# A change to a kernel

A Trainium2 kernel in raw Bass. Each change is traced through the code before it is run; then its result is given, and at the end why.

## The inputs

From the reference program:

~~~python
kernel_name = 'mk_adaln_ffn_d2_seqx_r8_b0f2a8'
~~~

The reference program's inputs, by name, type and shape:

~~~text
x: float32 [128, 32, 512]
itok_B_0_15: int32 [128]
itok_B_0_30: int32 [128]
L0_cond_weights: float32 [16, 32, 32]
L0_ffn_W_base: float32 [512, 512]
L0_ffn_b_base: float32 [512]
L0_ffn_enc0: float32 [32, 512]
L0_ffn_enc1: float32 [8, 512]
L0_ffn_coefs0: float32 [3, 512, 32]
L0_ffn_coefs1: float32 [3, 512, 8]
L0_ffn_mask0: bool [3, 512, 32]
L0_ffn_mask1: bool [3, 512, 8]
L1_cond_weights: float32 [32, 32, 32]
L1_ffn_kernel: bool [512, 512]
L1_ffn_scale: float32 []
~~~

## The kernel

This version passes the check below.

~~~python
from contextlib import ExitStack
import numpy as np
import concourse.bass as bass
from concourse import mybir
from concourse.bass import IndirectOffsetOnAxis
P = 128
SAMPLES, C, T = 128, 32, 512
PER_TILE = P // C
TILES = SAMPLES // PER_TILE
CHUNKS = T // P
KINDS0, KINDS1 = 16, 32
EXPERTS, R0, R1 = 3, 32, 8
R = R0 + R1
HALF = T // 2 + 1
SCALING = 16.0 / 32.0
LAYERS = 2
RING = 3
FIRST_MIX = 2
MIDDLE = TILES - 2
def fourier_basis():
    t = np.arange(HALF, dtype=np.float64)
    f = np.empty((T, HALF), np.float64)
    f[0] = 1.0 / np.sqrt(T)
    for k in range(1, (T - 1) // 2 + 1):
        angle = 2.0 * np.pi * ((k * t) % T) / T
        f[2 * k - 1] = np.sqrt(2.0 / T) * np.cos(angle)
        f[2 * k] = np.sqrt(2.0 / T) * np.sin(angle)
        f[2 * k, t * 2 % T == 0] = 0.0
    f[T - 1] = np.where(t % 2 == 0, 1.0, -1.0) / np.sqrt(T)
    return np.ascontiguousarray(f.reshape(P, CHUNKS // 2, 2, HALF).transpose(2, 0, 1, 3).astype(np.float32))
def build(nc, x, kind0, kind1, mix0, w_base, b_base, enc0, enc1, coefs0, coefs1, mask0, mask1,
          mix1, sign_bits, scale, basis, out):
    f32, f32r, u8 = mybir.dt.float32, mybir.dt.float32r, mybir.dt.uint8
    i32, u32 = mybir.dt.int32, mybir.dt.uint32
    ALU, ACT = mybir.AluOpType, mybir.ActivationFunctionType
    bf16 = mybir.dt.bfloat16
    x_tiles = x.rearrange("(n s) c t -> n (s c) t", s=PER_TILE)
    out_tiles = out.rearrange("(n s) c t -> n (s c) t", s=PER_TILE)
    mix_rows = [mix.rearrange("k c d -> (k c) d") for mix in (mix0, mix1)]
    ctx = ExitStack()
    with ctx:
        def sb(name, shape, dt):
            return ctx.enter_context(nc.sbuf_tensor(name, shape, dt))
        def bank(name):
            return ctx.enter_context(nc.psum_tensor(name, [P, T], f32))
        def sem(name):
            return ctx.enter_context(nc.semaphore(name))
        kinds = sb("kinds", [P, LAYERS, SAMPLES], i32)
        channel = sb("channel", [P, 1], i32)
        partition = sb("partition", [P, 1], i32)
        row_of = sb("row_of", [P, TILES, LAYERS], i32)
        row_now = sb("row_now", [P, RING, LAYERS], i32)
        gathered = sb("gathered", [P, RING, LAYERS, C], f32)
        blocks = sb("blocks", [P, RING, LAYERS, P], f32)
        idle = sb("idle", [P, T], bf16)
        w_sb = sb("w_sb", [P, CHUNKS, T], f32)
        basis_sb = sb("basis_sb", [P, 2, CHUNKS // 2, HALF], f32)
        coefs_sb = sb("coefs_sb", [P, EXPERTS, CHUNKS * R], f32)
        masks_sb = sb("masks_sb", [P, EXPERTS, CHUNKS * R], u8)
        masked = sb("masked", [P, EXPERTS, CHUNKS * R], f32)
        pair = sb("pair", [P, CHUNKS * R], f32)
        decode = sb("decode", [P, CHUNKS, P], f32)
        enc_sb = sb("enc_sb", [P, T], f32)
        odd_part = sb("odd_part", [P, HALF], f32)
        mirrored = sb("mirrored", [P, HALF], f32)
        constant2 = sb("constant2", [P, 1], f32)
        spectrum = sb("spectrum", [P, T], f32)
        bits_sb = sb("bits_sb", [P, CHUNKS, T], u8)
        a_high = sb("a_high", [P, CHUNKS, T], f32r)
        a_low = sb("a_low", [P, CHUNKS, T], f32r)
        b_sign = sb("b_sign", [P, CHUNKS, T], f32r)
        ident = sb("ident", [P, P], f32)
        bias = sb("bias", [P, T], f32)
        scale_sb = sb("scale_sb", [P, 1], f32)
        warm = sb("warm", [P, 1], f32)
        x_in = sb("x_in", [P, RING, T], f32)
        x1 = sb("x1", [P, RING, T], f32)
        y0_high = sb("y0_high", [P, T], f32r)
        y0_low = sb("y0_low", [P, T], f32r)
        y1_high = sb("y1_high", [P, T], f32r)
        y1_low = sb("y1_low", [P, T], f32r)
        y0_ps, y1_ps, f0_ps, f1_ps = bank("y0_ps"), bank("y1_ps"), bank("f0_ps"), bank("f1_ps")
        a_ps = [bank(f"a_ps{k}") for k in range(CHUNKS)]
        halves = [slice(half * T // 2, (half + 1) * T // 2) for half in range(2)]
        end_ps = [a_ps[half][:, 0:T // 2] for half in range(2)]
        odd_ps, even_ps = y1_ps[:, 0:HALF], f1_ps[:, 0:HALF]
        kinds_loaded, partition_ready, channel_ready, row_of_ready = sem("partition_ready"), sem("kinds_loaded"), sem("channel_ready"), sem("row_of_ready")
        blocks_zero, idle_zero = sem("blocks_zero"), sem("idle_zero")
        w_loaded = [sem(f"w_loaded{half}") for half in range(2)]
        basis_loaded = [sem(f"basis_loaded{parity}") for parity in range(2)]
        coefs_loaded, masks_loaded = sem("coefs_loaded"), sem("masks_loaded")
        enc_loaded, bits_loaded, bias_loaded, scale_loaded = (
            sem("enc_loaded"), sem("bits_loaded"), sem("bias_loaded"), sem("scale_loaded"))
        ident_zero, ident_ready = sem("ident_zero"), sem("ident_ready")
        masked_ready, pair_ready, decode_ready = sem("masked_ready"), sem("pair_ready"), sem("decode_ready")
        enc_zero, decode_zero = sem("enc_zero"), sem("decode_zero")
        odd_done, even_done, odd_ready = sem("odd_done"), sem("even_done"), sem("odd_ready")
        constant_ready, mirrored_ready, spectrum_ready = sem("constant_ready"), sem("mirrored_ready"), sem("spectrum_ready")
        a_done, a_high_ready, a_low_ready, b_ready = sem("a_done"), sem("a_high_ready"), sem("a_low_ready"), sem("b_ready")
        x_loaded = [sem(f"x_loaded{s}") for s in range(RING)]
        stored = [sem(f"stored{s}") for s in range(RING)]
        rows_gathered = [sem(f"rows_gathered{s}") for s in range(RING)]
        rows_named = sem("rows_named")
        expanded = sem("expanded")
        ended = sem("ended")
        biased = sem("biased")
        mixed0, y0_high_ready, y0_low_ready, fed0, x1_ready = (
            sem("mixed0"), sem("y0_high_ready"), sem("y0_low_ready"), sem("fed0"), sem("x1_ready"))
        mixed1, y1_high_ready, y1_low_ready, fed1, out_ready = (
            sem("mixed1"), sem("y1_high_ready"), sem("y1_low_ready"), sem("fed1"), sem("out_ready"))
        block = ctx.enter_context(nc.Block())
        def load_w(queue, half):
            part = slice(half * T // 2, (half + 1) * T // 2)
            queue.dma_start(w_sb[:, :, part], w_base.rearrange("(c p) d -> p c d", p=P)[:, :, part]).then_inc(w_loaded[half], 16)
        @block.sync
        def _(sp):
            sp.dma_start(kinds[:, 0, :], kind0.partition_broadcast(P)).then_inc(kinds_loaded, 16)
            load_w(sp, 0)
            sp.dma_start(coefs_sb[:, :, CHUNKS * R0:], coefs1.rearrange("e (p q) r -> p e (q r)", q=CHUNKS)).then_inc(coefs_loaded, 16)
            sp.dma_start(basis_sb[:, 1], basis[1]).then_inc(basis_loaded[1], 16)
            sp.wait_ge(enc_zero, 1)
            sp.dma_start(enc_sb[0:R0, :], enc0).then_inc(enc_loaded, 16)
            sp.dma_start(enc_sb[R0:R, :], enc1).then_inc(enc_loaded, 16)
            sp.dma_start(bias[:, :], b_base.partition_broadcast(P)).then_inc(bias_loaded, 16)
            sp.dma_start(x_in[:, 1, :], x_tiles[1]).then_inc(x_loaded[1], 16)
            sp.dma_start(bits_sb[:, :, :], sign_bits.rearrange("(c p) f -> p c f", p=P)).then_inc(bits_loaded, 16)
            sp.dma_start(scale_sb[:, :], scale.partition_broadcast(P)).then_inc(scale_loaded, 16)
            sp.dma_start(x_in[:, 2, :], x_tiles[2]).then_inc(x_loaded[2], 16)
            def load(tile, slot):
                sp.wait_ge(mixed0, tile - RING + 1)
                sp.wait_ge(biased, tile - RING + 1)
                sp.dma_start(x_in[:, slot, :], x_tiles[bass.ds(tile, 1)].rearrange("a p t -> (a p) t")
                             ).then_inc(x_loaded[slot], 16)
            def store(tile, slot):
                sp.wait_ge(out_ready, tile + 1)
                sp.dma_start(out_tiles[bass.ds(tile, 1)].rearrange("a p t -> (a p) t"), x1[:, slot, :]
                             ).then_inc(stored[slot], 16)
            looped = (TILES - RING) // RING * RING
            with sp.Fori(0, looped, RING) as base:
                for u in range(RING):
                    load(base + u + RING, u)
                    store(base + u, u)
            for tile in range(looped, TILES - 1):
                if tile + RING < TILES:
                    load(tile + RING, tile % RING)
                store(tile, tile % RING)
            for half, columns in enumerate(halves):
                sp.wait_ge(out_ready, TILES + half)
                sp.dma_start(out_tiles[TILES - 1][:, columns], x1[:, (TILES - 1) % RING, columns]).then_inc(ended, 16)
            for slot in range(RING):
                sp.wait_ge(stored[slot], 16 * len(range(slot, TILES - 1, RING)))
            sp.wait_ge(ended, 32)
        @block.gpsimd
        def _(pool):
            pool.dma_start(masks_sb[:, :, 0:CHUNKS * R0], mask0.rearrange("e (p q) r -> p e (q r)", q=CHUNKS)).then_inc(masks_loaded, 16)
            pool.dma_start(masks_sb[:, :, CHUNKS * R0:], mask1.rearrange("e (p q) r -> p e (q r)", q=CHUNKS)).then_inc(masks_loaded, 16)
            nc.gpsimd.iota(partition[:, :], pattern=[[0, 1]], base=0, channel_multiplier=1).then_inc(partition_ready, 1)
            nc.gpsimd.memset(ident[:, :], 0.0).then_inc(ident_zero, 1)
            pool.wait_ge(ident_zero, 1)
            nc.gpsimd.affine_select(out=ident[:, :], in_=ident[:, :], compare_op=ALU.not_equal, fill=1.0, base=0,
                                    pattern=[[-1, P]], channel_multiplier=1).then_inc(ident_ready, 1)
            nc.gpsimd.memset(enc_sb[:, :], 0.0).then_inc(enc_zero, 1)
            def gather(rows, slot):
                for layer in range(LAYERS):
                    nc.gpsimd.indirect_dma_start(gathered[:, slot, layer, :], None, mix_rows[layer],
                                                 IndirectOffsetOnAxis(rows[:, layer:layer + 1].bitcast(u32), 0)
                                                 ).then_inc(rows_gathered[slot], 16)
            def add_bias(slot, turn):
                pool.wait_ge(x_loaded[slot], 16 * turn + 16)
                nc.gpsimd.tensor_tensor(out=x1[:, slot, :], in0=x_in[:, slot, :], in1=bias[:, :],
                                        op=ALU.add).then_inc(biased, 1)
            def name_rows(tile, slot):
                nc.gpsimd.tensor_copy(row_now[:, slot, :], row_of[:, bass.ds(tile, 1), :].rearrange("p a l -> p (a l)")
                                      ).then_inc(rows_named, 1)
            def prepare(tile, slot, turn, recycled=True, more=True):
                if more:
                    pool.wait_ge(expanded, PER_TILE * (tile + 1))
                    name_rows(tile + RING, slot)
                    pool.wait_ge(rows_named, tile + 1)
                if recycled:
                    pool.wait_ge(stored[slot], 16 * turn)
                add_bias(slot, turn)
                if more:
                    gather(row_now[:, slot, :], slot)
            pool.wait_ge(row_of_ready, PER_TILE)
            gather(row_of[:, 0, :], 0)
            for slot in range(1, RING):
                gather(row_of[:, slot, :], slot)
            pool.wait_ge(bias_loaded, 16)
            for slot in range(RING):
                prepare(slot, slot, 0, recycled=False)
            with pool.Fori(1, TILES // RING - 1) as turn:
                for slot in range(RING):
                    prepare(turn * RING + slot, slot, turn)
            for tile in range((TILES // RING - 1) * RING, TILES):
                prepare(tile, tile % RING, tile // RING, more=(tile + RING < TILES))
        @block.scalar
        def _(act):
            act.dma_start(kinds[:, 1, :], kind1.partition_broadcast(P)).then_inc(kinds_loaded, 16)
            act.dma_start(coefs_sb[:, :, 0:CHUNKS * R0], coefs0.rearrange("e (p q) r -> p e (q r)", q=CHUNKS)).then_inc(coefs_loaded, 16)
            act.dma_start(basis_sb[:, 0], basis[0]).then_inc(basis_loaded[0], 16)
            act.dma_start(x_in[:, 0, :], x_tiles[0]).then_inc(x_loaded[0], 16)
            load_w(act, 1)
            act.wait_ge(idle_zero, 1)
            nc.scalar.activation(warm[:, :], idle[:, 0:1], ACT.Copy)
            def expand(slot, turn):
                act.wait_ge(rows_gathered[slot], 16 * LAYERS * (turn + 1))
                for j in range(PER_TILE):
                    part = slice(j * C, (j + 1) * C)
                    nc.scalar.activation(blocks[part, slot, :, part], gathered[part, slot, :, :], ACT.Copy).then_inc(expanded, 1)
            act.wait_ge(odd_done, 1)
            nc.scalar.activation(odd_part[:, :], odd_ps, ACT.Copy, scale=SCALING).then_inc(odd_ready, 1)
            act.wait_ge(blocks_zero, 1)
            expand(0, 0)
            def high0(count):
                act.wait_ge(mixed0, count)
                nc.scalar.activation(y0_high[:, :], y0_ps[:, :], ACT.Copy).then_inc(y0_high_ready, 1)
            def high1(count):
                act.wait_ge(mixed1, count)
                nc.scalar.activation(y1_high[:, :], y1_ps[:, :], ACT.Copy).then_inc(y1_high_ready, 1)
            for k in range(CHUNKS):
                if k == FIRST_MIX:
                    high0(1)
                act.wait_ge(a_done, k + 1)
                nc.scalar.activation(a_high[:, k, :], a_ps[k][:, :], ACT.Copy).then_inc(a_high_ready, 1)
            expand(1, 0)
            expand(2, 0)
            high0(2)
            with act.Fori(0, MIDDLE // RING - 1) as turn:
                for u in range(RING):
                    high1(turn * RING + u + 1)
                    expand(u, turn + 1)
                    high0(turn * RING + u + 3)
            for tile in range(MIDDLE - RING, MIDDLE):
                high1(tile + 1)
                if tile + RING < TILES:
                    expand(tile % RING, tile // RING + 1)
                high0(tile + 3)
            high1(TILES - 1)
            high1(TILES)
        @block.vector
        def _(dve):
            nc.vector.memset(idle[:, :], 0.0).then_inc(idle_zero, 1)
            nc.vector.memset(blocks[:, :, :, :], 0.0).then_inc(blocks_zero, 1)
            nc.vector.memset(decode[:, :, :], 0.0).then_inc(decode_zero, 1)
            dve.wait_ge(partition_ready, 1)
            nc.vector.tensor_scalar(channel[:, :], partition[:, :], C - 1, None, ALU.bitwise_and).then_inc(channel_ready, 1)
            dve.wait_ge(channel_ready, 1)
            dve.wait_ge(kinds_loaded, 16 * LAYERS)
            for j in range(PER_TILE):
                part = slice(j * C, (j + 1) * C)
                nc.vector.tensor_scalar(row_of[part, :, :].rearrange("p n l -> p l n"), kinds[part, :, j::PER_TILE], float(C), channel[part, :],
                                        ALU.mult, ALU.add).then_inc(row_of_ready, 1)
            dve.wait_ge(coefs_loaded, 32)
            dve.wait_ge(masks_loaded, 32)
            nc.vector.tensor_tensor(out=masked[:, :, :], in0=coefs_sb[:, :, :], in1=masks_sb[:, :, :], op=ALU.mult).then_inc(masked_ready, 1)
            dve.wait_ge(masked_ready, 1)
            nc.vector.tensor_tensor(out=pair[:, :], in0=masked[:, 0, :], in1=masked[:, 1, :], op=ALU.add).then_inc(pair_ready, 1)
            dve.wait_ge(pair_ready, 1)
            dve.wait_ge(decode_zero, 1)
            for first, rank, at in ((0, R0, 0), (CHUNKS * R0, R1, R0)):
                part = slice(first, first + CHUNKS * rank)
                nc.vector.tensor_tensor(out=decode[:, :, at:at + rank], in0=pair[:, part].rearrange("p (q r) -> p q r", r=rank),
                                        in1=masked[:, 2, part].rearrange("p (q r) -> p q r", r=rank), op=ALU.add).then_inc(decode_ready, 1)
            dve.wait_ge(odd_ready, 1)
            nc.vector.tensor_scalar(constant2[:, :], odd_part[:, 0:1], 2.0, None, ALU.mult).then_inc(constant_ready, 1)
            dve.wait_ge(constant_ready, 1)
            nc.vector.tensor_scalar(mirrored[:, :], odd_part[:, :], -1.0, constant2[:, :], ALU.mult, ALU.add).then_inc(mirrored_ready, 1)
            dve.wait_ge(mirrored_ready, 1)
            dve.wait_ge(even_done, 1)
            nc.vector.scalar_tensor_tensor(out=spectrum[:, 0:HALF], in0=even_ps, scalar=SCALING, in1=odd_part[:, :],
                                           op0=ALU.mult, op1=ALU.add).then_inc(spectrum_ready, 1)
            nc.vector.scalar_tensor_tensor(out=spectrum[:, T - 1:HALF - 1:-1], in0=even_ps[:, 1:HALF - 1], scalar=SCALING,
                                           in1=mirrored[:, 1:HALF - 1], op0=ALU.mult, op1=ALU.add).then_inc(spectrum_ready, 1)
            def low0(count):
                dve.wait_ge(y0_high_ready, count)
                nc.vector.tensor_tensor(out=y0_low[:, :], in0=y0_ps[:, :], in1=y0_high[:, :].bitcast(f32),
                                        op=ALU.subtract).then_inc(y0_low_ready, 1)
            def low1(count):
                dve.wait_ge(y1_high_ready, count)
                nc.vector.tensor_tensor(out=y1_low[:, :], in0=y1_ps[:, :], in1=y1_high[:, :].bitcast(f32),
                                        op=ALU.subtract).then_inc(y1_low_ready, 1)
            def residual0(slot, count):
                dve.wait_ge(biased, count)
                dve.wait_ge(fed0, count)
                nc.vector.tensor_tensor(out=x1[:, slot, :], in0=f0_ps[:, :], in1=x1[:, slot, :],
                                        op=ALU.add).then_inc(x1_ready, 1)
            def residual1(slot, count):
                dve.wait_ge(fed1, count)
                nc.vector.scalar_tensor_tensor(out=x1[:, slot, :], in0=f1_ps[:, :], scalar=scale_sb[:, 0:1],
                                               in1=x1[:, slot, :], op0=ALU.mult, op1=ALU.add).then_inc(out_ready, 1)
            for k in range(CHUNKS):
                if k == FIRST_MIX:
                    low0(1)
                dve.wait_ge(a_high_ready, k + 1)
                nc.vector.tensor_tensor(out=a_low[:, k, :], in0=a_ps[k][:, :], in1=a_high[:, k, :].bitcast(f32),
                                        op=ALU.subtract).then_inc(a_low_ready, 1)
            residual0(0, 1)
            dve.wait_ge(bits_loaded, 16)
            nc.vector.tensor_scalar(b_sign[:, :, :], bits_sb[:, :, :], 2.0, -1.0, ALU.mult, ALU.add).then_inc(b_ready, 1)
            low0(2)
            dve.wait_ge(scale_loaded, 16)
            with dve.Fori(1, 1 + MIDDLE, RING) as base:
                for u in range(RING):
                    low1(base + u)
                    residual0((1 + u) % RING, base + u + 1)
                    low0(base + u + 2)
                    residual1(u, base + u)
            low1(TILES - 1)
            residual0((TILES - 1) % RING, TILES)
            dve.wait_ge(fed1, TILES - 1)
            low1(TILES)
            residual1((TILES - 2) % RING, TILES - 1)
            for half, columns in enumerate(halves):
                dve.wait_ge(fed1, TILES + half)
                nc.vector.scalar_tensor_tensor(out=x1[:, (TILES - 1) % RING, columns], in0=end_ps[half], scalar=scale_sb[:, 0:1],
                                               in1=x1[:, (TILES - 1) % RING, columns], op0=ALU.mult, op1=ALU.add).then_inc(out_ready, 1)
        @block.tensor
        def _(pe):
            pe.wait_ge(idle_zero, 1)
            def warm_up(count):
                for _ in range(count):
                    nc.tensor.matmul(f0_ps[:, :], idle[:, 0:P], idle[:, :], start=True, stop=True)
            def turn_w(half):
                pe.wait_ge(w_loaded[half], 16)
                for k in (2 * half, 2 * half + 1):
                    for c in range(CHUNKS):
                        nc.tensor.matmul(a_ps[k][:, c * P:(c + 1) * P], w_sb[:, c, k * P:(k + 1) * P], ident[:, :],
                                         start=(c == 0), stop=False, is_transpose=True, skip_group_check=True)
            warm_up(10)
            pe.wait_ge(ident_ready, 1)
            turn_w(0)
            warm_up(2)
            pe.wait_ge(decode_ready, 2)
            for parity, to, done in ((0, odd_ps, odd_done), (1, even_ps, even_done)):
                pe.wait_ge(basis_loaded[parity], 16)
                for n in range(CHUNKS // 2):
                    last = nc.tensor.matmul(to, decode[:, 2 * n + parity, :], basis_sb[:, parity, n, :],
                                            start=(n == 0), stop=(n == CHUNKS // 2 - 1))
                last.then_inc(done, 1)
            def mix(to, of, slot, layer):
                for k in range(CHUNKS):
                    last = nc.tensor.matmul(to[:, k * P:(k + 1) * P], of[:, k * P:(k + 1) * P],
                                            blocks[:, slot, layer, :], start=True, stop=True)
                return last
            def mix0_tile(tile, slot, turn):
                pe.wait_ge(x_loaded[slot], 16 * turn + 16)
                pe.wait_ge(expanded, PER_TILE * (tile + 1))
                mix(y0_ps, x_in[:, slot, :], slot, 0).then_inc(mixed0, 1)
            def mix1_tile(tile, slot):
                pe.wait_ge(x1_ready, tile + 1)
                mix(y1_ps, x1[:, slot, :], slot, 1).then_inc(mixed1, 1)
            def feed0(count, first=False):
                pe.wait_ge(y0_high_ready, count)
                def high(k):
                    if first:
                        pe.wait_ge(a_low_ready, k + 1)
                    for a in (a_high, a_low):
                        last = nc.tensor.matmul(f0_ps[:, :], y0_high[:, k * P:(k + 1) * P], a[:, k, :],
                                                start=(k == 0 and a is a_high), stop=(k == CHUNKS - 1 and a is a_low))
                    return last
                for k in range(CHUNKS - 1):
                    high(k)
                pe.wait_ge(y0_low_ready, count)
                if first:
                    pe.wait_ge(a_high_ready, CHUNKS)
                for k in range(CHUNKS):
                    nc.tensor.matmul(f0_ps[:, :], y0_low[:, k * P:(k + 1) * P], a_high[:, k, :], start=False, stop=False)
                high(CHUNKS - 1).then_inc(fed0, 1)
            def feed1_high(count, to=f1_ps[:, :], columns=slice(0, T)):
                pe.wait_ge(y1_high_ready, count)
                for k in range(CHUNKS):
                    nc.tensor.matmul(to, y1_high[:, k * P:(k + 1) * P], b_sign[:, k, columns], start=(k == 0), stop=False)
            def feed1_low(count, to=f1_ps[:, :], columns=slice(0, T)):
                pe.wait_ge(y1_low_ready, count)
                for k in range(CHUNKS):
                    last = nc.tensor.matmul(to, y1_low[:, k * P:(k + 1) * P], b_sign[:, k, columns],
                                            start=False, stop=(k == CHUNKS - 1))
                last.then_inc(fed1, 1)
            turn_w(1)
            pe.wait_ge(enc_loaded, 32)
            pe.wait_ge(spectrum_ready, 2)
            for k in range(CHUNKS):
                if k == FIRST_MIX:
                    mix0_tile(0, 0, 0)
                nc.tensor.matmul(a_ps[k][:, :], enc_sb[:, k * P:(k + 1) * P], spectrum[:, :],
                                 start=False, stop=True, skip_group_check=True).then_inc(a_done, 1)
            feed0(1, first=True)
            mix0_tile(1, 1, 0)
            def step(tile, u, turn, first=False):
                mix1_tile(tile - 1, u % RING)
                feed0(tile + 1)
                mix0_tile(tile + 1, (u + 2) % RING, turn)
                if first:
                    pe.wait_ge(b_ready, 1)
                else:
                    pe.wait_ge(out_ready, tile - 1)
                feed1_high(tile)
                feed1_low(tile)
            for u in range(RING):
                step(1 + u, u, (2 + u) // RING, first=(u == 0))
            with pe.Fori(1, MIDDLE // RING) as turn:
                for u in range(RING):
                    step(turn * RING + 1 + u, u, turn + (2 + u) // RING)
            mix1_tile(TILES - 2, (TILES - 2) % RING)
            feed0(TILES)
            pe.wait_ge(out_ready, TILES - 2)
            feed1_high(TILES - 1)
            mix1_tile(TILES - 1, (TILES - 1) % RING)
            feed1_low(TILES - 1)
            for half in range(2):
                feed1_high(TILES, end_ps[half], halves[half])
            for half in range(2):
                feed1_low(TILES, end_ps[half], halves[half])
INPUTS = ["x", "itok_B_0_15", "itok_B_0_30", "L0_cond_weights", "L0_ffn_W_base", "L0_ffn_b_base", "L0_ffn_enc0",
          "L0_ffn_enc1", "L0_ffn_coefs0", "L0_ffn_coefs1", "L0_ffn_mask0", "L0_ffn_mask1", "L1_cond_weights",
          "L1_ffn_kernel", "L1_ffn_scale"]
def kernel(**inputs):
    import concourse.bacc as bacc
    from concourse.bass_utils import run_bass_kernel_spmd
    nc = bacc.Bacc("TRN2", target_bir_lowering=False, num_devices=1)
    arrays = {name: np.ascontiguousarray(inputs[name]) for name in INPUTS}
    arrays["fourier_basis"] = fourier_basis()
    args = [nc.dram_tensor(f"in_{name}", a.shape, mybir.dt.from_np(a.dtype), kind="ExternalInput").ap()
            for name, a in arrays.items()]
    out = nc.dram_tensor("out_x", (SAMPLES, C, T), mybir.dt.float32, kind="ExternalOutput").ap()
    build(nc, *args, out)
    result = run_bass_kernel_spmd(nc, [{f"in_{name}": a for name, a in arrays.items()}], core_ids=[0])
    return result.results[0]["out_x"]
~~~

## The check

Each version is built for the chip and then run in the instruction-level simulator with its race detector on. The run must end, and the outputs must be finite and agree with the reference within bounds. A version can fail by a data race, a semaphore race, a deadlock, NaN or inf, wrong values, a read of memory that it has not written, or a refusal by the build. The simulator fills memory that was never written with NaN and refuses most reads of bytes that still belong to an earlier tile.

## Change 1, to the kernel above

~~~diff
--- before.py
+++ after.py
@@ -15,7 +15,7 @@
 SCALING = 16.0 / 32.0
 LAYERS = 2
 RING = 3
-FIRST_MIX = 2
+FIRST_MIX = 3
 MIDDLE = TILES - 2
 def fourier_basis():
     t = np.arange(HALF, dtype=np.float64)
@@ -61,10 +61,13 @@
         pair = sb("pair", [P, CHUNKS * R], f32)
         decode = sb("decode", [P, CHUNKS, P], f32)
         enc_sb = sb("enc_sb", [P, T], f32)
+        enc_halves = sb("enc_halves", [P, T], f32r)
         odd_part = sb("odd_part", [P, HALF], f32)
         mirrored = sb("mirrored", [P, HALF], f32)
         constant2 = sb("constant2", [P, 1], f32)
         spectrum = sb("spectrum", [P, T], f32)
+        spectrum_high = sb("spectrum_high", [P, T], f32r)
+        spectrum_low = sb("spectrum_low", [P, T], f32r)
         bits_sb = sb("bits_sb", [P, CHUNKS, T], u8)
         a_high = sb("a_high", [P, CHUNKS, T], f32r)
         a_low = sb("a_low", [P, CHUNKS, T], f32r)
@@ -83,8 +86,10 @@
         a_ps = [bank(f"a_ps{k}") for k in range(CHUNKS)]
         halves = [slice(half * T // 2, (half + 1) * T // 2) for half in range(2)]
         end_ps = [a_ps[half][:, 0:T // 2] for half in range(2)]
+        mirror_halves = [slice(0, HALF), slice(HALF, T)]
         odd_ps, even_ps = y1_ps[:, 0:HALF], f1_ps[:, 0:HALF]
-        kinds_loaded, partition_ready, channel_ready, row_of_ready = sem("partition_ready"), sem("kinds_loaded"), sem("channel_ready"), sem("row_of_ready")
+        kinds_loaded, partition_ready, channel_ready, row_of_ready = (
+            sem("kinds_loaded"), sem("partition_ready"), sem("channel_ready"), sem("row_of_ready"))
         blocks_zero, idle_zero = sem("blocks_zero"), sem("idle_zero")
         w_loaded = [sem(f"w_loaded{half}") for half in range(2)]
         basis_loaded = [sem(f"basis_loaded{parity}") for parity in range(2)]
@@ -96,6 +101,8 @@
         enc_zero, decode_zero = sem("enc_zero"), sem("decode_zero")
         odd_done, even_done, odd_ready = sem("odd_done"), sem("even_done"), sem("odd_ready")
         constant_ready, mirrored_ready, spectrum_ready = sem("constant_ready"), sem("mirrored_ready"), sem("spectrum_ready")
+        enc_high_ready, enc_halves_ready = sem("enc_high_ready"), sem("enc_halves_ready")
+        spectrum_high_ready, spectrum_low_ready = sem("spectrum_high_ready"), sem("spectrum_low_ready")
         a_done, a_high_ready, a_low_ready, b_ready = sem("a_done"), sem("a_high_ready"), sem("a_low_ready"), sem("b_ready")
         x_loaded = [sem(f"x_loaded{s}") for s in range(RING)]
         stored = [sem(f"stored{s}") for s in range(RING)]
@@ -112,6 +119,9 @@
         def load_w(queue, half):
             part = slice(half * T // 2, (half + 1) * T // 2)
             queue.dma_start(w_sb[:, :, part], w_base.rearrange("(c p) d -> p c d", p=P)[:, :, part]).then_inc(w_loaded[half], 16)
+        def load_enc(queue, row):
+            queue.dma_start(enc_sb[row:row + R0, :], enc0).then_inc(enc_loaded, 16)
+            queue.dma_start(enc_sb[row + R0:row + R, :], enc1).then_inc(enc_loaded, 16)
         @block.sync
         def _(sp):
             sp.dma_start(kinds[:, 0, :], kind0.partition_broadcast(P)).then_inc(kinds_loaded, 16)
@@ -119,8 +129,7 @@
             sp.dma_start(coefs_sb[:, :, CHUNKS * R0:], coefs1.rearrange("e (p q) r -> p e (q r)", q=CHUNKS)).then_inc(coefs_loaded, 16)
             sp.dma_start(basis_sb[:, 1], basis[1]).then_inc(basis_loaded[1], 16)
             sp.wait_ge(enc_zero, 1)
-            sp.dma_start(enc_sb[0:R0, :], enc0).then_inc(enc_loaded, 16)
-            sp.dma_start(enc_sb[R0:R, :], enc1).then_inc(enc_loaded, 16)
+            load_enc(sp, 0)
             sp.dma_start(bias[:, :], b_base.partition_broadcast(P)).then_inc(bias_loaded, 16)
             sp.dma_start(x_in[:, 1, :], x_tiles[1]).then_inc(x_loaded[1], 16)
             sp.dma_start(bits_sb[:, :, :], sign_bits.rearrange("(c p) f -> p c f", p=P)).then_inc(bits_loaded, 16)
@@ -184,7 +193,11 @@
                     gather(row_now[:, slot, :], slot)
             pool.wait_ge(row_of_ready, PER_TILE)
             gather(row_of[:, 0, :], 0)
-            for slot in range(1, RING):
+            gather(row_of[:, 1, :], 1)
+            pool.wait_ge(enc_high_ready, 1)
+            nc.gpsimd.tensor_tensor(out=enc_halves[P // 2:P, :], in0=enc_sb[P // 2:P, :], in1=enc_halves[P // 2:P, :].bitcast(f32),
+                                    op=ALU.subtract).then_inc(enc_halves_ready, 1)
+            for slot in range(2, RING):
                 gather(row_of[:, slot, :], slot)
             pool.wait_ge(bias_loaded, 16)
             for slot in range(RING):
@@ -200,6 +213,8 @@
             act.dma_start(coefs_sb[:, :, 0:CHUNKS * R0], coefs0.rearrange("e (p q) r -> p e (q r)", q=CHUNKS)).then_inc(coefs_loaded, 16)
             act.dma_start(basis_sb[:, 0], basis[0]).then_inc(basis_loaded[0], 16)
             act.dma_start(x_in[:, 0, :], x_tiles[0]).then_inc(x_loaded[0], 16)
+            act.wait_ge(enc_zero, 1)
+            load_enc(act, P // 2)
             load_w(act, 1)
             act.wait_ge(idle_zero, 1)
             nc.scalar.activation(warm[:, :], idle[:, 0:1], ACT.Copy)
@@ -208,8 +223,13 @@
                 for j in range(PER_TILE):
                     part = slice(j * C, (j + 1) * C)
                     nc.scalar.activation(blocks[part, slot, :, part], gathered[part, slot, :, :], ACT.Copy).then_inc(expanded, 1)
+            act.wait_ge(enc_loaded, 64)
+            nc.scalar.activation(enc_halves[:, :], enc_sb[:, :], ACT.Copy).then_inc(enc_high_ready, 1)
             act.wait_ge(odd_done, 1)
             nc.scalar.activation(odd_part[:, :], odd_ps, ACT.Copy, scale=SCALING).then_inc(odd_ready, 1)
+            for n, columns in enumerate(mirror_halves):
+                act.wait_ge(spectrum_ready, n + 1)
+                nc.scalar.activation(spectrum_high[:, columns], spectrum[:, columns], ACT.Copy).then_inc(spectrum_high_ready, 1)
             act.wait_ge(blocks_zero, 1)
             expand(0, 0)
             def high0(count):
@@ -260,8 +280,11 @@
             dve.wait_ge(decode_zero, 1)
             for first, rank, at in ((0, R0, 0), (CHUNKS * R0, R1, R0)):
                 part = slice(first, first + CHUNKS * rank)
-                nc.vector.tensor_tensor(out=decode[:, :, at:at + rank], in0=pair[:, part].rearrange("p (q r) -> p q r", r=rank),
-                                        in1=masked[:, 2, part].rearrange("p (q r) -> p q r", r=rank), op=ALU.add).then_inc(decode_ready, 1)
+                for row in (0, P // 2):
+                    nc.vector.tensor_tensor(out=decode[:, :, row + at:row + at + rank],
+                                            in0=pair[:, part].rearrange("p (q r) -> p q r", r=rank),
+                                            in1=masked[:, 2, part].rearrange("p (q r) -> p q r", r=rank),
+                                            op=ALU.add).then_inc(decode_ready, 1)
             dve.wait_ge(odd_ready, 1)
             nc.vector.tensor_scalar(constant2[:, :], odd_part[:, 0:1], 2.0, None, ALU.mult).then_inc(constant_ready, 1)
             dve.wait_ge(constant_ready, 1)
@@ -289,6 +312,10 @@
                 dve.wait_ge(fed1, count)
                 nc.vector.scalar_tensor_tensor(out=x1[:, slot, :], in0=f1_ps[:, :], scalar=scale_sb[:, 0:1],
                                                in1=x1[:, slot, :], op0=ALU.mult, op1=ALU.add).then_inc(out_ready, 1)
+            for n, columns in enumerate(mirror_halves):
+                dve.wait_ge(spectrum_high_ready, n + 1)
+                nc.vector.tensor_tensor(out=spectrum_low[:, columns], in0=spectrum[:, columns], in1=spectrum_high[:, columns].bitcast(f32),
+                                        op=ALU.subtract).then_inc(spectrum_low_ready, 1)
             for k in range(CHUNKS):
                 if k == FIRST_MIX:
                     low0(1)
@@ -331,7 +358,7 @@
             pe.wait_ge(ident_ready, 1)
             turn_w(0)
             warm_up(2)
-            pe.wait_ge(decode_ready, 2)
+            pe.wait_ge(decode_ready, 4)
             for parity, to, done in ((0, odd_ps, odd_done), (1, even_ps, even_done)):
                 pe.wait_ge(basis_loaded[parity], 16)
                 for n in range(CHUNKS // 2):
@@ -378,13 +405,16 @@
                                             start=False, stop=(k == CHUNKS - 1))
                 last.then_inc(fed1, 1)
             turn_w(1)
-            pe.wait_ge(enc_loaded, 32)
-            pe.wait_ge(spectrum_ready, 2)
+            pe.wait_ge(enc_halves_ready, 1)
+            pe.wait_ge(spectrum_high_ready, 2)
             for k in range(CHUNKS):
-                if k == FIRST_MIX:
-                    mix0_tile(0, 0, 0)
-                nc.tensor.matmul(a_ps[k][:, :], enc_sb[:, k * P:(k + 1) * P], spectrum[:, :],
+                nc.tensor.matmul(a_ps[k][:, :], enc_halves[:, k * P:(k + 1) * P], spectrum_high[:, :],
+                                 start=False, stop=False, skip_group_check=True)
+            pe.wait_ge(spectrum_low_ready, 2)
+            for k in range(CHUNKS):
+                nc.tensor.matmul(a_ps[k][:, :], enc_halves[:, k * P:(k + 1) * P], spectrum_low[:, :],
                                  start=False, stop=True, skip_group_check=True).then_inc(a_done, 1)
+            mix0_tile(0, 0, 0)
             feed0(1, first=True)
             mix0_tile(1, 1, 0)
             def step(tile, u, turn, first=False):
~~~

### Trace

1. Hunks, in order.
   - `FIRST_MIX` goes from 2 to 3 (ACT and DVE loops).
   - New SBUF `enc_halves`, `spectrum_high`, `spectrum_low`, each [128,512] f32r.
   - `mirror_halves` is 0:257 and 257:512. The semaphore name strings of kinds/partition are swapped back.
   - Four new semaphores.
   - `load_enc(queue,row)` is called by SP at row 0 and by ACT at row 64, after ACT waits for `enc_zero`.
   - Pool: gather 1 is unrolled, a wait on `enc_high_ready` and a subtract into `enc_halves[64:128]` are added, and gather 2 follows.
   - ACT: copy to `enc_halves`, then two copies to `spectrum_high`.
   - DVE: decode is written at rows 0 and 64, so there are four increments; two `spectrum_low` subtracts are added.
   - PE: `decode_ready` 4; two f32r passes into `a_ps`; `mix0_tile(0)` moves after both passes.

2. Names. The old line bound the variable `kinds_loaded` to a semaphore called "partition_ready" and the reverse. Every user goes through the variable, so only labels change.

3. Encoder load. Pool zeroes all 128 rows of `enc_sb` and increments `enc_zero`. SP waits on it and writes rows 0:32 and 32:40. ACT waits on it and writes rows 64:96 and 96:104. The four destinations are disjoint. `enc_loaded` totals 4*16 = 64, and its one reader is `act.wait_ge(enc_loaded, 64)`. Could increments from two queues meet that wait early? 64 is the full sum, so every one of the 64 increments has to arrive. The Trainium skill's DMA page warns only about waits on partial counts of transfers in flight, and this is not one.

4. `enc_halves`. ACT writes all rows rounded to f32r, then increments `enc_high_ready`. Pool waits for 1, then computes rows 64:128 as `enc_sb - enc_halves` in place. Input and output of the in-place operand have identical addresses and order, so each element is read before its own replacement. Pool's read of `enc_sb` follows its memset and ACT's DMAs through enc_zero, enc_loaded, enc_high_ready. Both operands are SBUF, so the ban on Pool touching PSUM does not apply. All three operands start at partition 64 with 64 rows. Rows 40:64 and 104:128 are 0, and 0-0 = 0. PE waits only for `enc_halves_ready`; does that cover ACT's rows 0:64? Pool increments it after its own wait on ACT's completion, so the chain covers them.

5. Decode. For rank 32 (`at`=0) the columns are 0:32 and 64:96; for rank 8 (`at`=32), 32:40 and 96:104. All are disjoint and inside 128. Inputs are [128,4,32] or [128,4,8], matching the outputs. Increments are 2*2 = 4, and PE waits for 4. The memset is covered by `dve.wait_ge(decode_zero, 1)`. As stationary operand, decode now gives output rows 64:104 equal to rows 0:40, with zeros in 40:64 and 104:128. Spectrum is therefore finite everywhere and duplicated.

6. Spectrum ranges. HALF = 257. The first write covers 0:257. The second, `T - 1:HALF - 1:-1`, covers 511 down to 257, 255 elements, matching `even_ps[:, 1:256]`. ACT's copies 0:257 and 257:512 therefore depend on increments 1 and 2 respectively. Both increments come from DVE in FIFO order, so value 1 identifies the first write. DVE's low halves wait `spectrum_high_ready` 1 and 2, produced by ACT in order. DVE's reads of its own `spectrum` are ordered through ACT's wait and increment, not through program order alone.

7. Arithmetic. With eh, el the two enc halves and sh, sl the spectrum halves, pass one contracts over 128 rows: eh*sh + el*sh. Pass two gives eh*sl + el*sl. The sum is (eh+el)*(sh+sl), that is enc*spectrum to the split precision, with no factor of two, because the lower rows hold the residual rather than a second copy. Both matmul operands are f32r, written directly as f32r by ACT, DVE or Pool. The Pool write is the only f32r write by that engine. Is it legal? The Trainium skill states no dtype bar there; `x1` already gets a Pool `tensor_tensor` at f32, the same 4-byte width, with f32r differing by rounding. Some risk of a builder rule remains.

8. PSUM accumulation. In `turn_w`, c=0 has start set and clears the bank's bits; c=1..3 overwrite their clear columns. The skill's PSUM page says an fp32 transpose does set bits on its outputs, so both later passes with `start=False` add onto W transposed. `turn_w(1)` precedes both passes, and `turn_w(0)` came earlier. Neither `warm_up` (f0_ps) nor the basis matmuls (y1_ps, f1_ps) touch `a_ps` banks. `skip_group_check=True` stands on both passes.

9. Bank conflicts. `a_done` comes only on pass two, so when it reaches k+1 bank k is finished. ACT reads bank k while PE writes banks beyond k. DVE reads bank k after `a_high_ready` k+1, that is after ACT's read. ACT reads odd_ps in y1_ps while PE writes f1_ps: different banks. `mix1_tile(0)` overwrites y1_ps only after `x1_ready`, which follows `odd_ready` through DVE. f1_ps is rewritten after `b_ready`, later on DVE than the even reads.

10. Moved mix with FIRST_MIX = 3. ACT order: a_high 0,1,2, then wait `mixed0`>=1, y0_high, a_high 3. PE issues all four `a_done` first, then `mix0_tile(0)`, which needs `x_loaded[0]` 16 and `expanded` 4 (ACT's `expand(0,0)`, before its loop). DVE: a_low 0,1,2, low0(1), a_low 3. PE in `feed0(first)`: y0_high_ready 1; high(0..2) need a_low_ready 1..3, met before low0; y0_low_ready 1; a_high_ready 4; high(3) needs a_low_ready 4. No cycle. `mix0_tile(1)` rewrites y0_ps after `y0_low_ready` 1, DVE's last read of it.

11. Deadlock across new waits. ACT waits enc_loaded 64 (needs Pool's enc_zero only), odd_done (needs PE: ident, w half 0, decode 4, basis 0), then spectrum_ready (needs even_done, basis 1). PE reaches even before `turn_w(1)`, and load_w half 1 was issued by ACT before any of those waits. Pool waits row_of_ready 4 (DVE, kinds), then enc_high_ready from ACT, which wants nothing from Pool's gathers at that point. `expand(0,0)` needs gather 0, issued before Pool's new wait. `expand(2,0)` needs gather 2, issued after it. `prepare(0)` needs expanded 4, which arrives after spectrum_high; PE's `enc_halves_ready` does not depend on that. Closed.

12. Later loops. Steps tile 1, a middle turn and TILES-1 = 31 keep their counts: rows_gathered, mixed0, biased and expanded get the same number of increments. Gather slots are 0, 1, then 2 from `range(2, RING)`, none doubled. Space grows by 6 KiB per partition over roughly 80 KiB. Banks stay at 8.

13. No fault follows from the lines. The riskiest new access is PE reading `enc_halves`, written by two engines; `pool.wait_ge(enc_high_ready, 1)` before the subtract and `pe.wait_ge(enc_halves_ready, 1)` close it. The leftover doubt is a builder rule on a Pool f32r output. The forecast is that the version passes.

Verdict before the run: it passes the check (chance of passing: 90 in 100).

### Result

The version failed with a data race.

~~~text
RaceCondition: Serialization hazard (Pool instruction with Q7 core 4 reading SBUF partitions 64-79 then Pool instruction with Q7 core 0 reading SBUF partitions 64-79): the earlier instruction completes at semaphore $143 >= 32 and engine Pool has only waited for $143 >= 0 when the current instruction issues; two Q7 cores both reading, or both writing, the same 16 SBUF partitions at the same time can corrupt data and hang the Pool engine (seen on trn2 hardware). Make the Pool engine wait for the earlier instruction's completion before it issues the current one.
Earlier instruction:
I-159 :  PL DMACopy out=[dt.float32@gathered_set+32:[[192, 128], [1, 32]]] in=[dt.float32@in_L1_cond_weights_set:[[32, 1024], [1, 32]], dt.uint32@row_of_set+1:[[64, 128], [1, 1]], R[Pool_last_index_157]] queue=qPoolDynamic mode=Copy oob_is_err=True cce_op=AluOpType.bypass single_packet=False ant_dge_precooked=False  update:S[rows_gathered0]+=16
Current instruction:
I-167 :  PL TensorTensor wait:S[enc_high_ready]>=1 out=[dt.float32r@enc_halves_set+32768:[[512, 64], [1, 512]]] in=[dt.float32@enc_sb_set+32768:[[512, 64], [1, 512]], dt.float32@enc_halves_set+32768:[[512, 64], [1, 512]]] op=AluOpType.subtract  update:S[enc_halves_ready]++1
~~~

## Trying a fix

The new Pool subtract takes `enc_halves[P // 2:P, :]`, an operand starting at partition 64. Q7 cores are counted from that start, so core 0 handles partitions 64-79. The earlier instruction, layer 1 of `gather(row_of[:, 0, :], 0)`, reads its offsets from partition 0, so core 4 reads 64-79. Its completion is count 32 of `rows_gathered0` (two layers of 16); Pool has waited for 0 there, and `enc_high_ready` comes from ACT without that gather. Gather 1 before the subtract and gather 2 after it meet the same hazard. A repair needs completion waits on both sides or an engine without Q7 cores. DVE is chosen: one move removes all three conflicts. Pool's other compute operands start at partition 0.

~~~diff
--- before.py
+++ after.py
@@ -195,7 +195,4 @@
             gather(row_of[:, 0, :], 0)
             gather(row_of[:, 1, :], 1)
-            pool.wait_ge(enc_high_ready, 1)
-            nc.gpsimd.tensor_tensor(out=enc_halves[P // 2:P, :], in0=enc_sb[P // 2:P, :], in1=enc_halves[P // 2:P, :].bitcast(f32),
-                                    op=ALU.subtract).then_inc(enc_halves_ready, 1)
             for slot in range(2, RING):
                 gather(row_of[:, slot, :], slot)
@@ -286,4 +283,7 @@
                                             in1=masked[:, 2, part].rearrange("p (q r) -> p q r", r=rank),
                                             op=ALU.add).then_inc(decode_ready, 1)
+            dve.wait_ge(enc_high_ready, 1)
+            nc.vector.tensor_tensor(out=enc_halves[P // 2:P, :], in0=enc_sb[P // 2:P, :], in1=enc_halves[P // 2:P, :].bitcast(f32),
+                                    op=ALU.subtract).then_inc(enc_halves_ready, 1)
             dve.wait_ge(odd_ready, 1)
             nc.vector.tensor_scalar(constant2[:, :], odd_part[:, 0:1], 2.0, None, ALU.mult).then_inc(constant_ready, 1)
~~~

Pool keeps only operands that start at partition 0, so this core mismatch is gone. DVE waits for `enc_high_ready`, which follows all 64 counts of `enc_loaded`; PE still waits for `enc_halves_ready` 1. ACT reaches its encoder copy before needing DVE's spectrum, so no cycle forms. Both SBUF inputs start at partition 64, the same quadrant. No count or space total changes. The remaining risk is a later fault that the first error hid, perhaps in the split passes. Chance of passing: 88 in 100.

The patched version passed the check.

The run confirms that, with the subtract on DVE, the whole check passes; the patched version was not run on a chip. It cures the fault: no Pool compute operand starts above partition 0 any more. The change keeps its split passes, but gives up running this subtract on Pool beside DVE's work: the spectrum steps on DVE now stand behind `dve.wait_ge(enc_high_ready, 1)`. The printed code shows no second place to mend. The two repairs that the try named were not the only ones: a Pool operand that starts at partition 0 would also match the gathers' cores. Nor were the three gathers the only conflicts: the Pool copy in `name_rows`, behind its wait on `expanded`, was not ordered after the subtract either, and the move removes that conflict too.

## Why change 1 failed

The deciding rule comes from the message: two Q7 cores must not both read, or both write, the same 16 partitions at once, and a compute instruction's cores count from its operand's start partition. Before the change every Pool compute operand started at partition 0, so each core served the same partitions as in the gathers. The message reports the hazard from trn2 hardware, so a chip is exposed too.

The trace in hindsight. Step 4 went wrong. It tested the Pool subtract for in-place order, PSUM and operand shape: "All three operands start at partition 64 with 64 rows." The start partition was treated as a legality matter only, and the cores serving those rows were never compared with those of the Pool instructions in front.

Step 11 noted that ACT, which raises `enc_high_ready`, "wants nothing from Pool's gathers at that point" and used this only against deadlock. The same fact shows that this wait covers no gather. Step 12 counted gather slots without asking what was still in flight. Step 13's "No fault follows from the lines" is the false conclusion that these omissions led to.

The printed lines sufficed, given the core rule. The Trainium skill's GPSIMD page warns that consecutive Pool instructions are no barrier between cores. Its stated case is a read after another core's write; the read-against-read form is the message's. The doubt left in steps 7 and 13, the f32r output of Pool, was not what the checker reported. The patched version has no such output.

To carry over. When a Pool compute instruction is added or moved, map its Q7 cores from its operand's start partition and compare them with every Pool instruction that may be in flight beside it, before or after, indirect gathers and their row-number reads included. Where different cores read, or write, the same 16 partitions, look for a wait whose chain includes the earlier instruction's completion.
